# A change to a kernel

A Trainium2 kernel in raw Bass for eight cores. Each change is traced through the code before it is run; then its result is given, and at the end why.

## The inputs

From the reference program:

~~~python
kernel_name = 'mk_recurrent_d1_jaxref_1024_1e9bef'
~~~

The reference program's inputs, by name, type and shape, before any split over the cores:

~~~text
L0_attn_x: float32 [16, 2048, 1024]
L0_attn_Wq: float32 [1024, 1024]
L0_attn_Wk: float32 [1024, 1024]
L0_attn_Wv: float32 [1024, 2048]
L0_attn_Wg: float32 [1024, 2048]
L0_attn_Wo: float32 [2048, 1024]
L0_attn_gn_weight: float32 [512]
L0_ffn_w_gate: int32 [3072, 1024]
L0_ffn_w_up: int32 [3072, 1024]
L0_ffn_w_down: int32 [1024, 3072]
~~~

## The kernel

This version passes the check below.

~~~python
import numpy as np
import ml_dtypes
import concourse.bass as bass
import concourse.mybir as mybir
from concourse.bass_utils import run_bass_kernel_spmd
BF = ml_dtypes.bfloat16
F32 = mybir.dt.float32
BF16 = mybir.dt.bfloat16
I32 = mybir.dt.int32
AF = mybir.ActivationFunctionType
ALU = mybir.AluOpType
NCORE = 8
SEQ = 2
T = 2048
D = 1024
H = 4
DV = 512
KC = D // 128
HID = 3072
HM = HID // 128
NB = 4
NCH = 16
EPS = 1e-5
Q127 = 1.0 / 127.0
SQRT2 = 1.4142135623730951
MAGIC = float(0x5F3759DF)
GAMMAS = [1.0 - 2.0 ** (-5.0 - h) for h in range(H)]
GC = [g ** 128 for g in GAMMAS]
class Sem:
    def __init__(self, nc, name):
        self.h = nc.alloc_semaphore(name)
        self.n = 0
class Lane:
    def __init__(self):
        self.q = []
        self.seen = {}
    def wait(self, *toks):
        for tok in toks:
            if tok is None:
                continue
            sem, v = tok
            if v <= 0 or self.seen.get(sem, 0) >= v:
                continue
            self.seen[sem] = v
            self.q.append((None, sem, v))
    def do(self, fn, sem=None, k=1):
        self.q.append((fn, sem, k))
        if sem is None:
            return None
        sem.n += k
        return (sem, sem.n)
    def replay(self, eng):
        for fn, sem, k in self.q:
            if fn is None:
                eng.wait_ge(sem.h, k)
            else:
                ins = fn(eng)
                if sem is not None:
                    ins.then_inc(sem.h, k)
def _host_consts():
    f = np.arange(128, dtype=np.float64)
    inv_freq = 1.0 / (10000.0 ** (2.0 * f / 256.0))
    ang = np.outer(inv_freq, np.arange(T, dtype=np.float64))
    cosb = np.cos(ang).astype(BF)
    sinb = np.sin(ang).astype(BF)
    j = np.arange(128)
    idm = np.zeros((128, 256), dtype=np.float64)
    idm[:, 0:128] = np.eye(128)
    idm[:, 128:256] = (j[None, :] >= j[:, None])
    sml = np.zeros((128, 8), dtype=np.float64)
    for h in range(H):
        sml[:, h] = GAMMAS[h] ** (127.0 - j)
        c = GAMMAS[h] ** (j + 1.0) / 16.0
        sml[:, 4 + h] = 1024.0 * EPS / (c * c)
    return cosb, sinb, idm.astype(BF), sml.astype(np.float32)
def build_nc():
    nc = bass.Bass("TRN2", target_bir_lowering=False)
    DT = nc.dram_tensor
    x_d = DT("x", [SEQ * T, D], F32, kind="ExternalInput")
    wq_d = DT("wq", [H, 128, 2048], F32, kind="ExternalInput")
    wk_d = DT("wk", [H, 128, 2048], F32, kind="ExternalInput")
    wv_d = DT("wv", [H, 128, 4096], F32, kind="ExternalInput")
    wg_d = DT("wgt", [H, 128, 4096], F32, kind="ExternalInput")
    wo_d = DT("wo", [128, 16 * D], F32, kind="ExternalInput")
    gn_d = DT("gn", [128, 4], F32, kind="ExternalInput")
    fgw_d = DT("fgw", [HM, 128, D], I32, kind="ExternalInput")
    fuw_d = DT("fuw", [HM, 128, D], I32, kind="ExternalInput")
    fdw_d = DT("fdw", [128, HM * D], I32, kind="ExternalInput")
    cos_d = DT("cosb", [128, T], BF16, kind="ExternalInput")
    sin_d = DT("sinb", [128, T], BF16, kind="ExternalInput")
    idm_d = DT("idm", [128, 256], BF16, kind="ExternalInput")
    sml_d = DT("sml", [128, 8], F32, kind="ExternalInput")
    wgu_bf = DT("wgu_bf", [HM, 128, 2048], BF16, kind="Internal")
    og_sp = DT("og_sp", [SEQ * NCH, 128, 2048], BF16, kind="Internal")
    out_d = DT("out", [SEQ * T, D], F32, kind="ExternalOutput")
    base = (nc.sbuf_base + 31) // 32 * 32
    room = (nc.sbuf_usable_end - base) // 32 * 32
    nc.alloc_sbuf_tensor("arena", [128, room // 2], BF16)
    pos = [base]
    def at(name, cols, dt, offset):
        return nc.alloc_sbuf_tensor_at(name, [128, cols], dt, offset=offset)
    def take(nbytes):
        o = pos[0]
        pos[0] += (nbytes + 31) // 32 * 32
        assert pos[0] <= base + room, (pos[0], base + room)
        return o
    def new(name, cols, dt):
        return at(name, cols, dt, take(cols * (4 if dt == F32 else 2)))
    cos_sb = new("cos_sb", T, BF16)
    sin_sb = new("sin_sb", T, BF16)
    idm_sb = new("idm_sb", 256, BF16)
    sml_sb = new("sml_sb", 8, F32)
    gn_sb = new("gn_sb", 4, F32)
    ss_sb = new("ss_sb", 4, F32)
    st_sb = new("st_sb", 2 * 12, F32)
    mv_sb = new("mv_sb", 2 * 2, F32)
    nl_sb = new("nl_sb", 2 * 4, F32)
    nr_sb = new("nr_sb", 4 * 4, F32)
    xnT = new("xnT", KC * T, BF16)
    o_wo = take(32768)
    wo_sb = at("wo_sb", 16 * D, BF16, o_wo)
    xa = at("xa", 8 * D, F32, o_wo)
    r1 = take(24576)
    wgu = at("wgu", 6 * 2048, BF16, r1)
    r2 = take(49152)
    wd_sb = at("wd_sb", HM * D, BF16, r2)
    WB = []
    for nm, o in (("A", r1), ("B", r2), ("C", r2 + 24576)):
        WB.append((at("wq" + nm, 2048, BF16, o), at("wk" + nm, 2048, BF16, o + 4096),
                   at("wv" + nm, 4096, BF16, o + 8192), at("wg" + nm, 4096, BF16, o + 16384)))
    r3 = take(24576)
    hT = at("hT", HM * 512, BF16, r3)
    BL = []
    for i in range(2):
        o = r3 + 12288 * i
        BL.append((at(f"qT{i}", 1024, BF16, o), at(f"kT{i}", 1024, BF16, o + 2048),
                   at(f"vt{i}", 2048, BF16, o + 4096), at(f"gg{i}", 2048, BF16, o + 8192)))
    z1 = take(8192)
    ogl = at("ogl", 2 * 2048, BF16, z1)
    Sb = [at("S0", 1024, BF16, z1), at("S1", 1024, BF16, z1 + 2048)]
    eraw = at("eraw", 2 * 1024, BF16, z1 + 4096)
    z2 = take(8192)
    ropeA = at("ropeA", 1024, BF16, z2)
    ropeB = at("ropeB", 1024, BF16, z2 + 2048)
    og = at("og", 2 * 512, BF16, z2 + 4096)
    st0 = at("st0", 4 * 12, F32, z2 + 6144)
    mv0 = at("mv0", 4 * 2, F32, z2 + 6400)
    nl0 = at("nl0", 20, F32, z2 + 6464)
    z3 = take(4096)
    ogst = at("ogst", 4 * 512, BF16, z3)
    ox = [at("ox0", D, F32, z3), at("ox1", D, F32, z2), at("ox2", D, F32, z2 + 4096)]
    z4 = take(4096)
    g2 = at("g2", D, F32, z4)
    atm = at("atm", 2 * 128, BF16, z4)
    ktok = at("ktok", 2 * 256, BF16, z4 + 512)
    dump = at("dump", 512, BF16, z4 + 1536)
    sg = new("sg", 3 * 512, BF16)
    xl = new("xl", 2 * D, F32)
    xn = new("xn", 2 * D, BF16)
    ring = [nc.alloc_psum_tensor(f"R{i}", [128, 512], F32) for i in range(3)]
    OA = nc.alloc_psum_tensor("OA", [128, 1024], F32)
    U = nc.alloc_psum_tensor("U", [128, 1024], F32)
    X = nc.alloc_psum_tensor("X", [128, 1024], BF16)
    S = {n: Sem(nc, n) for n in (
        "pe act dve poolc const wo0 "
        "xl0 xl1 xa0 xa1 xa2 xa3 xa4 xa5 xa6 xa7 ox0 ox1 ox2 st0 st1 st2 "
        "ogs0 ogs1 ogs2 ogs3 ogl0 ogl1 cs0 cs1 cs2 cs3 "
        "wgu0 wgu1 wgu2 wgu3 wgu4 wgu5 wdb wdc pc0 pc1 pc2 pc3 "
        "wqA wkA wvA wgA wqB wkB wvB wgB wqC wkC wvC wgC").split()}
    PE, ACT, DVE, POOL, SP = Lane(), Lane(), Lane(), Lane(), Lane()
    sPE, sACT, sDVE, sPC = S["pe"], S["act"], S["dve"], S["poolc"]
    def dma(lane, sem, out, in_):
        return lane.do(lambda e: e.dma_start(out=out, in_=in_), sem, 16)
    ring_free = [None] * 3
    ring_i = [0]
    free = {"X": None, "U": None, ("O", 0): None, ("O", 1): None}
    g2_free = [None]
    w_tok = {}
    w_use = [None] * 3
    xn_tok, xn_tile = {}, {}
    xl_tok, xl_free = [None] * 2, [None] * 2
    xn_free = [None] * 2
    blk_free = [dict(q=None, k=None, v=None, g=None) for _ in range(2)]
    rope_tok, v_tok, g_tok = {}, {}, {}
    rope_last = [None]
    eraw_free = [None] * 2
    t_const = [None]
    def consts():
        c = S["const"]
        for o_, i_ in ((idm_sb, idm_d), (sml_sb, sml_d), (gn_sb, gn_d)):
            t_const[0] = dma(SP, c, o_[:, :], i_[:, :])
    cs_tok = [None] * NB
    def cs_load(n):
        for o_, i_ in ((cos_sb, cos_d), (sin_sb, sin_d)):
            cs_tok[n] = dma(SP, S[f"cs{n}"], o_[:, n * 512:(n + 1) * 512], i_[:, n * 512:(n + 1) * 512])
    def rsqrt16(lane, sem, tok, v, y, a, z):
        lane.wait(tok)
        t = lane.do(lambda e: e.tensor_scalar(out=y.bitcast(I32), in0=v.bitcast(I32), scalar1=-0.5,
                                              scalar2=MAGIC, op0=ALU.mult, op1=ALU.add), sem)
        for p, q, c in ((y, z, -3.0), (z, y, -12.0)):
            lane.wait(t)
            t = lane.do(lambda e, p=p: e.tensor_scalar(out=a, in0=p, scalar1=p, scalar2=v,
                                                       op0=ALU.mult, op1=ALU.mult), sem)
            lane.wait(t)
            t = lane.do(lambda e, p=p, q=q, c=c: e.tensor_scalar(out=q, in0=a, scalar1=c, scalar2=p,
                                                                 op0=ALU.add, op1=ALU.mult), sem)
        return t
    def ln_load(s, t):
        b = t % 2
        SP.wait(xl_free[b])
        row = s * T + t * 128
        xl_tok[b] = dma(SP, S[f"xl{b}"], xl[:, b * D:(b + 1) * D], x_d[row:row + 128, :])
    def ln_norm(s, t):
        b = t % 2
        xs = xl[:, b * D:(b + 1) * D]
        DVE.wait(xl_tok[b])
        DVE.do(lambda e: e.bn_stats(out=st_sb[:, b * 12:b * 12 + 6], in_=xs[:, 0:512]))
        t0 = DVE.do(lambda e: e.bn_stats(out=st_sb[:, b * 12 + 6:b * 12 + 12], in_=xs[:, 512:1024]), sDVE)
        DVE.wait(t0)
        t1 = DVE.do(lambda e: e.bn_aggr(out=mv_sb[:, b * 2:b * 2 + 2], in_=st_sb[:, b * 12:b * 12 + 12]), sDVE)
        DVE.wait(t1)
        v_ = nl_sb[:, b * 4:b * 4 + 1]
        t2 = DVE.do(lambda e: e.tensor_scalar(out=v_, in0=mv_sb[:, b * 2 + 1:b * 2 + 2],
                                              scalar1=256.0, scalar2=256.0 * EPS, op0=ALU.mult, op1=ALU.add), sDVE)
        t2 = rsqrt16(DVE, sDVE, t2, v_, nl_sb[:, b * 4 + 1:b * 4 + 2], nl_sb[:, b * 4 + 2:b * 4 + 3],
                     nl_sb[:, b * 4 + 3:b * 4 + 4])
        DVE.wait(t2, xn_free[b])
        t3 = DVE.do(lambda e: e.tensor_scalar(out=xn[:, b * D:(b + 1) * D], in0=xs,
                                              scalar1=mv_sb[:, b * 2:b * 2 + 1],
                                              scalar2=nl_sb[:, b * 4 + 1:b * 4 + 2],
                                              op0=ALU.subtract, op1=ALU.mult), sDVE)
        xl_free[b] = t3
        return t3
    xa_tok, xa_free = [None] * 8, [None] * 8
    def xa_load(t):
        q = t % 8
        SP.wait(xa_free[q])
        xa_tok[q] = dma(SP, S[f"xa{q}"], xa[:, q * D:(q + 1) * D], x_d[t * 128:(t + 1) * 128, :])
    st_last = [None] * 4
    def ln0_stats(t):
        c = t % 4
        xs = xa[:, (t % 8) * D:(t % 8 + 1) * D]
        DVE.wait(xa_tok[t % 8], st_last[c])
        DVE.do(lambda e: e.bn_stats(out=st0[:, c * 12:c * 12 + 6], in_=xs[:, 0:512]))
        t0 = DVE.do(lambda e: e.bn_stats(out=st0[:, c * 12 + 6:c * 12 + 12], in_=xs[:, 512:1024]), sDVE)
        DVE.wait(t0)
        st_last[c] = DVE.do(lambda e: e.bn_aggr(out=mv0[:, c * 2:c * 2 + 2],
                                                in_=st0[:, c * 12:c * 12 + 12]), sDVE)
    def ln0_chain(c0, m):
        v, y, z, a, nb = (nl0[:, o + c0:o + c0 + m] for o in (0, 4, 8, 12, 16))
        mv = mv0[:, 2 * c0:2 * (c0 + m)].rearrange("p (t w) -> p w t", w=2)
        DVE.wait(st_last[c0 + m - 1])
        t = DVE.do(lambda e: e.tensor_scalar(out=v, in0=mv[:, 1, :], scalar1=256.0, scalar2=256.0 * EPS,
                                             op0=ALU.mult, op1=ALU.add), sDVE)
        DVE.wait(t)
        t = DVE.do(lambda e: e.tensor_scalar(out=y.bitcast(I32), in0=v.bitcast(I32), scalar1=-0.5,
                                             scalar2=MAGIC, op0=ALU.mult, op1=ALU.add), sDVE)
        for p, q, k in ((y, z, -3.0), (z, y, -12.0)):
            DVE.wait(t)
            t = DVE.do(lambda e, p=p: e.tensor_mul(out=a, in0=p, in1=p), sDVE)
            DVE.wait(t)
            t = DVE.do(lambda e: e.tensor_mul(out=a, in0=a, in1=v), sDVE)
            DVE.wait(t)
            t = DVE.do(lambda e, p=p, q=q, k=k: e.scalar_tensor_tensor(out=q, in0=a, scalar=k, in1=p,
                                                                       op0=ALU.add, op1=ALU.mult), sDVE)
        DVE.wait(t)
        return DVE.do(lambda e: e.scalar_tensor_tensor(out=nb, in0=mv[:, 0, :], scalar=-1.0, in1=y,
                                                       op0=ALU.mult, op1=ALU.mult), sDVE)
    def ln0_apply(t, t_chain):
        c, b = t % 4, t % 2
        xs = xa[:, (t % 8) * D:(t % 8 + 1) * D]
        dst = xn[:, b * D:(b + 1) * D]
        if b == 0:
            DVE.wait(t_chain, xn_free[b])
            tok = DVE.do(lambda e: e.tensor_scalar(out=dst, in0=xs, scalar1=mv0[:, c * 2:c * 2 + 1],
                                                   scalar2=nl0[:, 4 + c:5 + c],
                                                   op0=ALU.subtract, op1=ALU.mult), sDVE)
        else:
            ACT.wait(t_chain, xn_free[b])
            tok = ACT.do(lambda e: e.activation(out=dst, in_=xs, func=AF.Identity, scale=nl0[:, 4 + c:5 + c],
                                                bias=nl0[:, 16 + c:17 + c]), sACT)
        xa_free[t % 8] = tok
        st_last[c] = tok
        return tok
    def ln_trans(s, t, t_norm):
        b = t % 2
        PE.wait(t_const[0], t_norm, free["X"])
        def tr(e):
            for k in range(KC):
                ins = e.transpose(X[:, k * 128:(k + 1) * 128],
                                  xn[:, b * D + k * 128:b * D + (k + 1) * 128], idm_sb[:, 0:128])
            return ins
        t_pe = PE.do(tr, sPE)
        xn_free[b] = t_pe
        ACT.wait(t_pe)
        dst = xnT[:, :].rearrange("p (k t) -> p k t", k=KC)[:, :, t * 128:(t + 1) * 128]
        src = X[:, :].rearrange("p (k t) -> p k t", k=KC)
        t_ev = ACT.do(lambda e: e.copy(out=dst, in_=src), sACT)
        free["X"] = t_ev
        xn_tok[(s, t // 4)] = xn_tile[(s, t)] = t_ev
    def group(mm, *toks):
        r = ring_i[0] % 3
        ring_i[0] += 1
        PE.wait(ring_free[r], *toks)
        def go(e):
            for k in range(KC):
                l, m = mm(k)
                ins = e.matmul(ring[r][:, :], l, m, start=(k == 0), stop=(k == KC - 1))
            return ins
        return r, PE.do(go, sPE)
    def g_qk(s, bi, which, d):
        h, n = bi // 4, bi % 4
        wi = (0, 1, 2, 1)[h]
        w = WB[wi][which]
        r, tok = group(lambda k: (w[:, k * 256 + d * 128:k * 256 + (d + 1) * 128],
                                  xnT[:, k * T + n * 512:k * T + (n + 1) * 512]),
                       w_tok[(s, h, which)], xn_tok[(s, n)])
        e0 = which * 1024 + d * 512
        ACT.wait(tok, eraw_free[which])
        t_ev = ACT.do(lambda e: e.copy(out=eraw[:, e0:e0 + 512], in_=ring[r][:, :]), sACT)
        ring_free[r] = t_ev
        if d == 1:
            rope(s, bi, which, t_ev)
    def rope(s, bi, which, t_ev):
        n, sl = bi % 4, bi % 2
        er = eraw[:, which * 1024:(which + 1) * 1024].rearrange("p (d t) -> p d t", d=2)
        c_ = cos_sb[:, n * 512:(n + 1) * 512].unsqueeze(1).to_broadcast([128, 2, 512])
        s_ = sin_sb[:, n * 512:(n + 1) * 512].unsqueeze(1).to_broadcast([128, 2, 512])
        A3 = ropeA[:, :].rearrange("p (d t) -> p d t", d=2)
        B3 = ropeB[:, :].rearrange("p (d t) -> p d t", d=2)
        dst = BL[sl][which]
        DVE.wait(cs_tok[n], t_ev, rope_last[0])
        DVE.do(lambda e: e.tensor_mul(out=A3, in0=er, in1=c_))
        t1 = DVE.do(lambda e: e.tensor_mul(out=B3, in0=er, in1=s_), sDVE)
        eraw_free[which] = t1
        DVE.wait(t1, blk_free[sl]["q" if which == 0 else "k"])
        DVE.do(lambda e: e.tensor_sub(out=dst[:, 0:512], in0=ropeA[:, 0:512], in1=ropeB[:, 512:1024]))
        rope_tok[(s, bi, which)] = DVE.do(
            lambda e: e.tensor_add(out=dst[:, 512:1024], in0=ropeA[:, 512:1024], in1=ropeB[:, 0:512]), sDVE)
        rope_last[0] = rope_tok[(s, bi, which)]
    def g_vg(s, bi, which, cc):
        h, n, sl = bi // 4, bi % 4, bi % 2
        wi = (0, 1, 2, 1)[h]
        w = WB[wi][which]
        t0 = n * 512 + cc * 128
        r, tok = group(lambda k: (xnT[:, k * T + t0:k * T + t0 + 128], w[:, k * 512:(k + 1) * 512]),
                       w_tok[(s, h, which)], xn_tile[(s, 4 * n + cc)])
        dst = BL[sl][which][:, cc * 512:(cc + 1) * 512]
        if which == 2:
            ACT.wait(t_const[0], tok, blk_free[sl]["v"])
            t_ev = ACT.do(lambda e: e.activation(out=dst, in_=ring[r][:, :], func=AF.Identity,
                                                 scale=sml_sb[:, h:h + 1]), sACT)
            v_tok[(s, bi, cc)] = t_ev
        else:
            ACT.wait(tok, blk_free[sl]["g"])
            t_ev = ACT.do(lambda e: e.activation(out=dst, in_=ring[r][:, :], func=AF.Silu), sACT)
            g_tok[(s, bi, cc)] = t_ev
        ring_free[r] = t_ev
        if which == 3 and cc == 3:
            w_use[wi] = tok
    def proj(s, bi, g):
        if g < 4:
            g_qk(s, bi, g // 2, g % 2)
        else:
            g_vg(s, bi, 2 if g < 8 else 3, g % 4)
    class Ret:
        def __init__(self, s):
            self.s = s
            self.m, self.kt, self.u, self.o, self.st, self.sq, self.og, self.ogt, self.r = (
                {} for _ in range(9))
            self.store = [ox_free[0]] * 4
            self.og_room = ox_free[2]
        def where(self, i):
            h, c = i // 16, i % 16
            bi = h * 4 + c // 4
            return h, c, bi, c % 4, bi % 2
        def at_kt(self, i):
            h, c, bi, cc, sl = self.where(i)
            qT, kT = BL[sl][0], BL[sl][1]
            r = ring_i[0] % 3
            ring_i[0] += 1
            PE.wait(rope_tok[(self.s, bi, 0)], rope_tok[(self.s, bi, 1)], ring_free[r])
            def sc(e):
                for d in range(2):
                    o = d * 512 + cc * 128
                    ins = e.matmul(ring[r][:, 0:128], kT[:, o:o + 128], qT[:, o:o + 128],
                                   start=(d == 0), stop=(d == 1))
                return ins
            t_at = PE.do(sc, sPE)
            DVE.wait(t_const[0], t_at, self.o.get(i - 2))
            a = (i % 2) * 128
            self.m[i] = DVE.do(lambda e: e.scalar_tensor_tensor(
                out=atm[:, a:a + 128], in0=ring[r][:, 0:128], scalar=float(1.0 / GC[h]),
                in1=idm_sb[:, 128:256], op0=ALU.mult, op1=ALU.mult), sDVE)
            ring_free[r] = self.m[i]
            if c == 15:
                return
            PE.wait(t_const[0], free["X"])
            def kt(e):
                for d in range(2):
                    o = d * 512 + cc * 128
                    ins = e.transpose(X[:, d * 128:(d + 1) * 128], kT[:, o:o + 128], idm_sb[:, 0:128])
                return ins
            t_kt = PE.do(kt, sPE)
            ACT.wait(t_kt, self.u.get(i - 2), g2_free[0])
            b = (i % 2) * 256
            self.kt[i] = ACT.do(lambda e: e.copy(out=ktok[:, b:b + 256], in_=X[:, 0:256]), sACT)
            free["X"] = self.kt[i]
        def upd(self, i):
            h, c, bi, cc, sl = self.where(i)
            if c == 15:
                return
            vt = BL[sl][2]
            b = (i % 2) * 256
            PE.wait(self.kt[i], v_tok[(self.s, bi, cc)], free["U"])
            def um(e):
                for d in range(2):
                    ins = e.matmul(U[:, d * 512:(d + 1) * 512], ktok[:, b + d * 128:b + (d + 1) * 128],
                                   vt[:, cc * 512:(cc + 1) * 512], start=True, stop=True)
                return ins
            self.u[i] = PE.do(um, sPE)
            DVE.wait(self.u[i], self.o.get(i - 1))
            dst, src = Sb[(c + 1) % 2], Sb[c % 2]
            if c == 0:
                self.st[i + 1] = DVE.do(lambda e: e.tensor_copy(out=dst[:, :], in_=U[:, :]), sDVE)
            else:
                DVE.wait(self.st[i])
                self.st[i + 1] = DVE.do(lambda e: e.scalar_tensor_tensor(
                    out=dst[:, :], in0=src[:, :], scalar=float(GC[h]), in1=U[:, :],
                    op0=ALU.mult, op1=ALU.add), sDVE)
            free["U"] = self.st[i + 1]
        def out(self, i):
            h, c, bi, cc, sl = self.where(i)
            qT, vt = BL[sl][0], BL[sl][2]
            a = (i % 2) * 128
            ob = (i % 2) * 512
            PE.wait(self.m[i], v_tok[(self.s, bi, cc)], free["O", i % 2])
            if c > 0:
                PE.wait(self.st[i])
            def om(e):
                ins = e.matmul(OA[:, ob:ob + 512], atm[:, a:a + 128], vt[:, cc * 512:(cc + 1) * 512],
                               start=True, stop=(c == 0))
                if c > 0:
                    for d in range(2):
                        o = d * 512 + cc * 128
                        ins = e.matmul(OA[:, ob:ob + 512], qT[:, o:o + 128],
                                       Sb[c % 2][:, d * 512:(d + 1) * 512], start=False, stop=(d == 1))
                return ins
            self.o[i] = PE.do(om, sPE)
            ACT.wait(self.o[i], self.og.get(i - 4), self.sq.get(i - 1))
            self.sq[i] = ACT.do(lambda e: e.activation(
                out=dump[:, :], in_=OA[:, ob:ob + 512], func=AF.Square, scale=SQRT2,
                accum_out=ss_sb[:, i % 4:i % 4 + 1]), sACT)
            q = i % 4
            POOL.wait(t_const[0], self.sq[i], self.og.get(i - 4))
            v_ = nr_sb[:, 4 * q:4 * q + 1]
            t = POOL.do(lambda e: e.tensor_scalar(
                out=v_, in0=ss_sb[:, q:q + 1], scalar1=sml_sb[:, 4 + h:5 + h], scalar2=None,
                op0=ALU.add), sPC)
            self.r[i] = rsqrt16(POOL, sPC, t, v_, nr_sb[:, 4 * q + 1:4 * q + 2],
                                nr_sb[:, 4 * q + 2:4 * q + 3], nr_sb[:, 4 * q + 3:4 * q + 4])
            if cc == 3:
                for w in "qkv":
                    blk_free[sl][w] = self.o[i]
            for f in paced.get((self.s, i), ()):
                f()
        def gate(self, i):
            h, c, bi, cc, sl = self.where(i)
            gg = BL[sl][3]
            q = i % 4
            DVE.wait(self.r[i], g_tok[(self.s, bi, cc)], self.ogt.get(i - 2), self.og_room)
            b = (i % 2) * 512
            self.og[i] = DVE.do(lambda e: e.scalar_tensor_tensor(
                out=og[:, b:b + 512], in0=OA[:, b:b + 512], scalar=nr_sb[:, 4 * q + 1:4 * q + 2],
                in1=gg[:, cc * 512:(cc + 1) * 512], op0=ALU.mult, op1=ALU.mult), sDVE)
            free["O", i % 2] = self.og[i]
            if cc == 3:
                blk_free[sl]["g"] = self.og[i]
        def og_t(self, i):
            h, c, bi, cc, sl = self.where(i)
            b = (i % 2) * 512
            PE.wait(self.og[i], free["X"])
            def tr(e):
                for j in range(4):
                    ins = e.transpose(X[:, j * 128:(j + 1) * 128], og[:, b + j * 128:b + (j + 1) * 128],
                                      idm_sb[:, 0:128])
                return ins
            self.ogt[i] = PE.do(tr, sPE)
            q = i % 4
            ACT.wait(self.ogt[i], self.store[q])
            t_ev = ACT.do(lambda e: e.copy(out=ogst[:, q * 512:(q + 1) * 512], in_=X[:, 0:512]), sACT)
            free["X"] = t_ev
            SP.wait(t_ev)
            self.store[q] = dma(SP, S[f"ogs{q}"], og_sp[self.s * NCH + c, :, h * 512:(h + 1) * 512],
                                ogst[:, q * 512:(q + 1) * 512])
        def slot(self, j):
            i, part = j // 3, j % 3
            if self.s == 0 and j < 4:
                if j == 1:
                    self.at_kt(0)
                elif j == 2:
                    self.upd(0)
                    self.at_kt(1)
                elif j == 3:
                    self.out(0)
                    self.upd(1)
                return
            if part == 0:
                if 0 <= i - 2 < 64:
                    self.og_t(i - 2)
                if 0 <= i < 64:
                    self.upd(i)
            elif part == 1:
                if 0 <= i + 1 < 64:
                    self.at_kt(i + 1)
                if 0 <= i - 1 < 64:
                    self.gate(i - 1)
            else:
                if 0 <= i < 64:
                    self.out(i)
    w_src = ((wq_d, "wq"), (wk_d, "wk"), (wv_d, "wv"), (wg_d, "wg"))
    def w_load(s, h, which):
        wi = (0, 1, 2, 1)[h]
        src, p = w_src[which]
        POOL.wait(w_use[wi])
        w_tok[(s, h, which)] = dma(POOL, S[p + "ABC"[wi]], WB[wi][which][:, :], src[h, :, :])
    pc_tok = [None] * 4
    def precast(m, up):
        q = m // 6
        pc_tok[q] = dma(POOL, S[f"pc{q}"], wgu_bf[m, :, up * 1024:(up + 1) * 1024], (fgw_d, fuw_d)[up][m, :, :])
    wo_tok = [None]
    def wo_load(q):
        POOL.wait(*xa_free)
        wo_tok[0] = dma(POOL, S["wo0"], wo_sb[:, q * 4096:(q + 1) * 4096], wo_d[:, q * 4096:(q + 1) * 4096])
    def wo_scale():
        POOL.wait(wo_tok[0], t_const[0])
        for k in range(16):
            wo_tok[0] = POOL.do(lambda e, k=k: e.tensor_scalar(
                out=wo_sb[:, k * D:(k + 1) * D], in0=wo_sb[:, k * D:(k + 1) * D],
                scalar1=gn_sb[:, k % 4:k % 4 + 1], scalar2=2.0, op0=ALU.mult, op1=ALU.mult), sPC)
    def wd_load(q):
        POOL.wait(w_use[1] if q < 4 else w_use[2])
        wd_tok[q // 4] = dma(POOL, S["wdb" if q < 4 else "wdc"], wd_sb[:, 3 * q * D:(3 * q + 3) * D],
                             fdw_d[:, 3 * q * D:(3 * q + 3) * D])
    paced = {}
    def pace(s, first, fns):
        for n, f in enumerate(fns):
            paced.setdefault((s, first + n), []).append(f)
    for s_ in range(SEQ):
        for h_, first in ((1, 0), (2, 12), (3, 32)):
            pace(s_, first, [lambda s_=s_, h_=h_, w=w: w_load(s_, h_, w) for w in range(4)])
        pace(s_, 48, [lambda q=q: wd_load(q) for q in range(4, 8)])
    pieces = [lambda m=m, up=up: precast(m, up) for m in range(HM) for up in range(2)]
    pace(0, 4, pieces[0:8])
    pace(0, 16, [lambda q=q: wo_load(q) for q in range(4)])
    pace(0, 20, pieces[8:20])
    pace(0, 36, pieces[20:48])
    wgu_tok = [None] * 6
    wgu_free = [None] * 6
    wd_tok = {}
    h_tok = {}
    sg_free = [None] * 3
    f_last = [None]
    n_wgu = [0]
    def wgu_load(m):
        q = n_wgu[0] % 6
        n_wgu[0] += 1
        SP.wait(wgu_free[q], pc_tok[m // 6])
        wgu_tok[q] = dma(SP, S[f"wgu{q}"], wgu[:, q * 2048:(q + 1) * 2048], wgu_bf[m, :, :])
    def gate_up(s, b, m, up):
        q = m % 6
        w0 = q * 2048 + up * 1024
        r, tok = group(lambda k: (wgu[:, w0 + k * 128:w0 + (k + 1) * 128],
                                  xnT[:, k * T + b * 512:k * T + (b + 1) * 512]),
                       wgu_tok[q], xn_tok[(s, b)])
        g0 = (m % 3) * 512
        if not up:
            ACT.wait(tok, sg_free[m % 3])
            t_ev = ACT.do(lambda e: e.activation(out=sg[:, g0:g0 + 512], in_=ring[r][:, :],
                                                 func=AF.Silu, scale=Q127), sACT)
            ring_free[r] = t_ev
            h_tok["g", m] = t_ev
        else:
            wgu_free[q] = tok
            DVE.wait(tok, h_tok["g", m], f_last[0])
            if b == 0:
                DVE.wait(*(blk_free[m // 12][w] for w in "qkvg"))
            t_ev = DVE.do(lambda e: e.tensor_mul(out=hT[:, m * 512:(m + 1) * 512], in0=sg[:, g0:g0 + 512],
                                                 in1=ring[r][:, :]), sDVE)
            ring_free[r] = t_ev
            sg_free[m % 3] = t_ev
            h_tok[m] = t_ev
        return tok
    ogl_tok, ogl_free = [None] * 2, [None] * 2
    ox_tok, ox_free = [None] * 3, [None] * 3
    def ogl_load(s, t, ret):
        q = t % 2
        SP.wait(ogl_free[q], *ret.store)
        ogl_tok[q] = dma(SP, S[f"ogl{q}"], ogl[:, q * 2048:(q + 1) * 2048], og_sp[s * NCH + t, :, :])
    def ox_load(s, t):
        q = t % 3
        row = s * T + t * 128
        SP.wait(ox_free[q])
        ox_tok[q] = dma(SP, S[f"ox{q}"], ox[q][:, :], x_d[row:row + 128, :])
    def tile_out(s, b, tt):
        t = b * 4 + tt
        PE.wait(free["U"], wd_tok[0], wd_tok[1])
        n_last = [None]
        def fm(e, k):
            for n in range(2):
                ins = e.matmul(U[:, n * 512:(n + 1) * 512],
                               hT[:, k * 512 + tt * 128:k * 512 + (tt + 1) * 128],
                               wd_sb[:, k * D + n * 512:k * D + (n + 1) * 512],
                               start=(k == 0), stop=(k == HM - 1))
            return ins
        for k in range(HM):
            PE.wait(h_tok[k])
            n_last[0] = PE.do(lambda e, k=k: fm(e, k), sPE if k == HM - 1 else None)
        t_f = n_last[0]
        f_last[0] = t_f
        ACT.wait(t_f, g2_free[0])
        t_g = ACT.do(lambda e: e.activation(out=g2[:, :], in_=U[:, :], func=AF.Silu,
                                            scale=Q127 * Q127), sACT)
        free["U"] = t_g
        PE.wait(ogl_tok[t % 2], wo_tok[0], free["O", 0], free["O", 1])
        def sm(e):
            for k in range(16):
                for n in range(2):
                    ins = e.matmul(OA[:, n * 512:(n + 1) * 512],
                                   ogl[:, (t % 2) * 2048 + k * 128:(t % 2) * 2048 + (k + 1) * 128],
                                   wo_sb[:, k * D + n * 512:k * D + (n + 1) * 512],
                                   start=(k == 0), stop=(k == 15))
            return ins
        t_s = PE.do(sm, sPE)
        ogl_free[t % 2] = t_s
        DVE.wait(t_s, t_g)
        t_m = DVE.do(lambda e: e.tensor_mul(out=g2[:, :], in0=g2[:, :], in1=OA[:, :]), sDVE)
        free["O", 0] = free["O", 1] = t_m
        DVE.wait(t_m, ox_tok[t % 3])
        t_a = DVE.do(lambda e: e.tensor_add(out=ox[t % 3][:, :], in0=ox[t % 3][:, :], in1=g2[:, :]), sDVE)
        g2_free[0] = t_a
        SP.wait(t_a)
        row = s * T + t * 128
        ox_free[t % 3] = dma(SP, S[f"st{t % 3}"], out_d[row:row + 128, :], ox[t % 3][:, :])
        return t_f, t_s
    xa_load(0)
    xa_load(1)
    w_load(0, 0, 2)
    w_load(0, 0, 3)
    consts()
    xa_load(2)
    xa_load(3)
    w_load(0, 0, 0)
    w_load(0, 0, 1)
    SP.wait(w_tok[(0, 0, 2)])
    cs_load(0)
    for t in range(4, 8):
        xa_load(t)
    pend = []
    ln_tok = {}
    for t0 in (0, 2):
        for t in (t0, t0 + 1):
            ln0_stats(t)
        tc_ = ln0_chain(t0, 2)
        for t in (t0, t0 + 1):
            ln_tok[t] = ln0_apply(t, tc_)
            if t < 2:
                ln_trans(0, t, ln_tok[t])
    for n in range(1, NB):
        cs_load(n)
    def ln0_step(bi, g):
        t = 4 * (bi + 1)
        if g < 4:
            ln0_stats(t + g)
            if g == 3:
                ln_tok["c"] = ln0_chain(0, 4)
        elif g in (4, 7):
            for u in range(2):
                tt = t + u + (2 if g == 7 else 0)
                ln_tok[tt] = ln0_apply(tt, ln_tok["c"])
                if tt + 4 < NCH:
                    xa_load(tt + 4)
        elif g in (5, 6, 8, 9):
            tt = t + (5, 6, 8, 9).index(g)
            ln_trans(0, tt, ln_tok[tt])
    for s in range(SEQ):
        ret = Ret(s)
        for bi in range(16):
            for n, g in enumerate((4, 5, 6, 7, 8, 9, 10, 11, 0, 1, 2, 3) if s == 0 and bi == 0 else range(12)):
                if s == 0 and bi < 3:
                    if bi == 0 and n in (2, 3):
                        ln_trans(0, n, ln_tok[n])
                    ln0_step(bi, n)
                ret.slot((bi - 1) * 12 + n)
                proj(s, bi, g)
                if s == 1 and bi == 0 and g == 2 and pend:
                    ln_trans(1, *pend.pop())
            if bi == 13:
                for q in range(6):
                    wgu_free[q] = w_use[0]
                n_wgu[0] = 0
                for m in range(6):
                    wgu_load(m)
        for q in range(4):
            wd_load(q)
        for b in range(NB):
            for m in range(HM):
                for up in range(2):
                    if b == 0:
                        ret.slot(180 + 2 * m + up)
                    gate_up(s, b, m, up)
                    if m == 1 and up == 1 and pend:
                        ln_trans(s + 1, *pend.pop())
                if m + 6 < HM:
                    wgu_load(m + 6)
                if s == 0 and b == 0 and m == 7:
                    wo_scale()
                if m == 18:
                    if b == 0:
                        ogl_free[0] = ogl_free[1] = ret.o[63]
                        SP.wait(rope_tok[(s, 15, 0)], rope_tok[(s, 15, 1)], *ret.store)
                    ogl_load(s, 4 * b, ret)
                    ogl_load(s, 4 * b + 1, ret)
                    ox_load(s, 4 * b)
                    if s + 1 < SEQ:
                        if b == 0:
                            ln_load(s + 1, 0)
                            ln_load(s + 1, 1)
            if b < NB - 1:
                for m in range(6):
                    wgu_load(m)
            elif s + 1 < SEQ:
                w_use[0] = wgu_free[5]
                for which in range(4):
                    w_load(s + 1, 0, which)
            for tt in range(4):
                t = 4 * b + tt
                if tt < 3:
                    ox_load(s, t + 1)
                t_f, t_s = tile_out(s, b, tt)
                if tt < 2:
                    ogl_load(s, t + 2, ret)
                if s + 1 < SEQ:
                    if pend:
                        ln_trans(s + 1, *pend.pop())
                    pend.append((t, ln_norm(s + 1, t)))
                    if t + 2 < NCH:
                        ln_load(s + 1, t + 2)
        if s + 1 < SEQ:
            for i in range(2):
                blk_free[i] = dict(q=f_last[0], k=f_last[0], v=f_last[0], g=f_last[0])
            eraw_free[0] = eraw_free[1] = t_s
            w_use[1] = w_use[2] = f_last[0]
            DVE.wait(ox_free[1])
    SP.wait(*ox_free)
    with nc.Block() as blk:
        @blk.sync
        def _(e):
            SP.replay(e)
        @blk.tensor
        def _(e):
            PE.replay(e)
        @blk.scalar
        def _(e):
            ACT.replay(e)
        @blk.vector
        def _(e):
            DVE.replay(e)
        @blk.gpsimd
        def _(e):
            POOL.replay(e)
    return nc
_NC_CACHE = None
def kernel(L0_attn_x, L0_attn_Wq, L0_attn_Wk, L0_attn_Wv, L0_attn_Wg,
           L0_attn_Wo, L0_attn_gn_weight, L0_ffn_w_gate, L0_ffn_w_up,
           L0_ffn_w_down):
    global _NC_CACHE
    f32 = lambda a: np.asarray(a, dtype=np.float32)
    i32 = lambda a: np.asarray(a, dtype=np.int32)
    C = np.ascontiguousarray
    x = f32(L0_attn_x)
    def heads(w, n):
        return C(f32(w).reshape(KC, 128, H, n).transpose(2, 1, 0, 3).reshape(H, 128, KC * n))
    wq, wk = heads(L0_attn_Wq, 256), heads(L0_attn_Wk, 256)
    wv, wg = heads(L0_attn_Wv, 512), heads(L0_attn_Wg, 512)
    wo = C(f32(L0_attn_Wo).reshape(16, 128, D).transpose(1, 0, 2).reshape(128, 16 * D))
    gn = C(f32(L0_attn_gn_weight).reshape(4, 128).T)
    def ffn(w):
        return C(i32(w).reshape(HM, 128, KC, 128).transpose(0, 3, 2, 1).reshape(HM, 128, D))
    fgw, fuw = ffn(L0_ffn_w_gate), ffn(L0_ffn_w_up)
    fdw = C(i32(L0_ffn_w_down).T.reshape(HM, 128, D).transpose(1, 0, 2).reshape(128, HM * D))
    cosb, sinb, idm, sml = _host_consts()
    if _NC_CACHE is None:
        _NC_CACHE = build_nc()
    nc = _NC_CACHE
    in_maps = []
    for c in range(NCORE):
        in_maps.append({
            "x": C(x[c * SEQ:(c + 1) * SEQ].reshape(SEQ * T, D)),
            "wq": wq, "wk": wk, "wv": wv, "wgt": wg, "wo": wo, "gn": gn,
            "fgw": fgw, "fuw": fuw, "fdw": fdw,
            "cosb": cosb, "sinb": sinb, "idm": idm, "sml": sml,
        })
    res = run_bass_kernel_spmd(nc, in_maps, core_ids=list(range(NCORE)))
    outs = [r["out"].reshape(SEQ, T, D) for r in res.results]
    return np.concatenate(outs, axis=0)
~~~

## The check

Each version is built for the chip and then run in the instruction-level simulator with its race detector on. The run must end, and the outputs must be finite and agree with the reference within bounds. A version can fail by a data race, a semaphore race, a deadlock, NaN or inf, wrong values, a read of memory that it has not written, or a refusal by the build. The simulator fills memory that was never written with NaN and refuses most reads of bytes that still belong to an earlier tile.

## Change 1, to the kernel above

~~~diff
--- before.py
+++ after.py
@@ -162,7 +162,7 @@
     U = nc.alloc_psum_tensor("U", [128, 1024], F32)
     X = nc.alloc_psum_tensor("X", [128, 1024], BF16)
     S = {n: Sem(nc, n) for n in (
-        "pe act dve poolc const wo0 "
+        "pe act dve poolc const gn wo0 "
         "xl0 xl1 xa0 xa1 xa2 xa3 xa4 xa5 xa6 xa7 ox0 ox1 ox2 st0 st1 st2 "
         "ogs0 ogs1 ogs2 ogs3 ogl0 ogl1 cs0 cs1 cs2 cs3 "
         "wgu0 wgu1 wgu2 wgu3 wgu4 wgu5 wdb wdc pc0 pc1 pc2 pc3 "
@@ -185,10 +185,12 @@
     rope_last = [None]
     eraw_free = [None] * 2
     t_const = [None]
+    gn_tok = [None]
     def consts():
-        c = S["const"]
-        for o_, i_ in ((idm_sb, idm_d), (sml_sb, sml_d), (gn_sb, gn_d)):
-            t_const[0] = dma(SP, c, o_[:, :], i_[:, :])
+        for o_, i_ in ((idm_sb, idm_d), (sml_sb, sml_d)):
+            t_const[0] = dma(SP, S["const"], o_[:, :], i_[:, :])
+    def gn_load():
+        gn_tok[0] = dma(SP, S["gn"], gn_sb[:, :], gn_d[:, :])
     cs_tok = [None] * NB
     def cs_load(n):
         for o_, i_ in ((cos_sb, cos_d), (sin_sb, sin_d)):
@@ -495,15 +497,27 @@
                                 ogst[:, q * 512:(q + 1) * 512])
         def slot(self, j):
             i, part = j // 3, j % 3
-            if self.s == 0 and j < 4:
-                if j == 1:
-                    self.at_kt(0)
-                elif j == 2:
-                    self.upd(0)
-                    self.at_kt(1)
-                elif j == 3:
-                    self.out(0)
-                    self.upd(1)
+            if self.s == 0 and j < 0:
+                return
+            u = j % 12 if self.s == 0 and j < 18 else -1
+            if u == 10:
+                self.gate(i - 1)
+                return
+            if u in (0, 1, 2, 3):
+                if u == 0 and i >= 2:
+                    self.og_t(i - 2)
+                elif u == 1:
+                    self.at_kt(i)
+                    if i:
+                        self.gate(i - 1)
+                elif u == 2:
+                    self.upd(i)
+                    self.at_kt(i + 1)
+                elif u == 3:
+                    self.out(i - 1)
+                    if i >= 2:
+                        self.og_t(i - 2)
+                    self.upd(i)
                 return
             if part == 0:
                 if 0 <= i - 2 < 64:
@@ -519,42 +533,46 @@
                 if 0 <= i < 64:
                     self.out(i)
     w_src = ((wq_d, "wq"), (wk_d, "wk"), (wv_d, "wv"), (wg_d, "wg"))
-    def w_load(s, h, which):
+    def w_load(s, h, which, j):
         wi = (0, 1, 2, 1)[h]
         src, p = w_src[which]
         POOL.wait(w_use[wi])
-        w_tok[(s, h, which)] = dma(POOL, S[p + "ABC"[wi]], WB[wi][which][:, :], src[h, :, :])
+        w_tok[(s, h, which)] = dma(POOL, S[p + "ABC"[wi]], WB[wi][which][:, j * 1024:(j + 1) * 1024],
+                                   src[h, :, j * 1024:(j + 1) * 1024])
+    def w_pieces(s, h):
+        return [(s, h, w, j) for w in (2, 3, 0, 1) for j in range(4 if w > 1 else 2)]
     pc_tok = [None] * 4
     def precast(m, up):
         q = m // 6
         pc_tok[q] = dma(POOL, S[f"pc{q}"], wgu_bf[m, :, up * 1024:(up + 1) * 1024], (fgw_d, fuw_d)[up][m, :, :])
     wo_tok = [None]
-    def wo_load(q):
+    def wo_load(k):
         POOL.wait(*xa_free)
-        wo_tok[0] = dma(POOL, S["wo0"], wo_sb[:, q * 4096:(q + 1) * 4096], wo_d[:, q * 4096:(q + 1) * 4096])
+        wo_tok[0] = dma(POOL, S["wo0"], wo_sb[:, k * D:(k + 1) * D], wo_d[:, k * D:(k + 1) * D])
     def wo_scale():
-        POOL.wait(wo_tok[0], t_const[0])
+        POOL.wait(wo_tok[0], gn_tok[0])
         for k in range(16):
             wo_tok[0] = POOL.do(lambda e, k=k: e.tensor_scalar(
                 out=wo_sb[:, k * D:(k + 1) * D], in0=wo_sb[:, k * D:(k + 1) * D],
                 scalar1=gn_sb[:, k % 4:k % 4 + 1], scalar2=2.0, op0=ALU.mult, op1=ALU.mult), sPC)
-    def wd_load(q):
-        POOL.wait(w_use[1] if q < 4 else w_use[2])
-        wd_tok[q // 4] = dma(POOL, S["wdb" if q < 4 else "wdc"], wd_sb[:, 3 * q * D:(3 * q + 3) * D],
-                             fdw_d[:, 3 * q * D:(3 * q + 3) * D])
+    def wd_load(m):
+        up = m // 12
+        POOL.wait(w_use[1 + up])
+        wd_tok[up] = dma(POOL, S["wdc" if up else "wdb"], wd_sb[:, m * D:(m + 1) * D], fdw_d[:, m * D:(m + 1) * D])
     paced = {}
-    def pace(s, first, fns):
+    def pace(s, first, last, fns):
         for n, f in enumerate(fns):
-            paced.setdefault((s, first + n), []).append(f)
+            paced.setdefault((s, first + n * (last - first + 1) // len(fns)), []).append(f)
     for s_ in range(SEQ):
-        for h_, first in ((1, 0), (2, 12), (3, 32)):
-            pace(s_, first, [lambda s_=s_, h_=h_, w=w: w_load(s_, h_, w) for w in range(4)])
-        pace(s_, 48, [lambda q=q: wd_load(q) for q in range(4, 8)])
+        for h_, first, last in ((1, 0, 7), (2, 16, 23), (3, 30, 37)):
+            pace(s_, first, last, [lambda a=a: w_load(*a) for a in w_pieces(s_, h_)])
+        pace(s_, 46, 61, [lambda m=m: wd_load(m) for m in range(12, 24)])
     pieces = [lambda m=m, up=up: precast(m, up) for m in range(HM) for up in range(2)]
-    pace(0, 4, pieces[0:8])
-    pace(0, 16, [lambda q=q: wo_load(q) for q in range(4)])
-    pace(0, 20, pieces[8:20])
-    pace(0, 36, pieces[20:48])
+    pace(0, 8, 15, pieces[0:16])
+    pace(0, 24, 29, pieces[16:28])
+    pace(0, 30, 37, pieces[28:32])
+    pace(0, 38, 45, [lambda k=k: wo_load(k) for k in range(16)])
+    pace(0, 46, 61, pieces[32:48])
     wgu_tok = [None] * 6
     wgu_free = [None] * 6
     wd_tok = {}
@@ -644,65 +662,77 @@
         ox_free[t % 3] = dma(SP, S[f"st{t % 3}"], out_d[row:row + 128, :], ox[t % 3][:, :])
         return t_f, t_s
     xa_load(0)
-    xa_load(1)
-    w_load(0, 0, 2)
-    w_load(0, 0, 3)
     consts()
-    xa_load(2)
-    xa_load(3)
-    w_load(0, 0, 0)
-    w_load(0, 0, 1)
-    SP.wait(w_tok[(0, 0, 2)])
+    for t in range(1, 4):
+        xa_load(t)
+    POOL.wait(xa_tok[2])
+    for a_ in w_pieces(0, 0):
+        w_load(*a_)
+    SP.wait(w_tok[(0, 0, 0)])
     cs_load(0)
     for t in range(4, 8):
         xa_load(t)
+    gn_load()
+    ln_tok = {}
+    def ln0_pair(t):
+        ln0_stats(t)
+        ln0_stats(t + 1)
+        t_c = ln0_chain(t % 4, 2)
+        ln_tok[t] = ln0_apply(t, t_c)
+        ln_tok[t + 1] = ln0_apply(t + 1, t_c)
     pend = []
-    ln_tok = {}
-    for t0 in (0, 2):
-        for t in (t0, t0 + 1):
-            ln0_stats(t)
-        tc_ = ln0_chain(t0, 2)
-        for t in (t0, t0 + 1):
-            ln_tok[t] = ln0_apply(t, tc_)
-            if t < 2:
-                ln_trans(0, t, ln_tok[t])
-    for n in range(1, NB):
-        cs_load(n)
-    def ln0_step(bi, g):
+    ln0_pair(0)
+    ln_trans(0, 0, ln_tok[0])
+    ln_trans(0, 1, ln_tok[1])
+    ln0_pair(2)
+    cs_load(1)
+    for t in range(8, 12):
+        xa_load(t)
+    def ln0_step(bi, n):
         t = 4 * (bi + 1)
-        if g < 4:
-            ln0_stats(t + g)
-            if g == 3:
+        if bi == 0:
+            if n in (2, 3):
+                ln_trans(0, n, ln_tok[n])
+            elif n in (8, 10):
+                ln0_pair(t + n - 8)
+            if n > 9:
+                ln_trans(0, t + n - 10, ln_tok[t + n - 10])
+            return
+        if bi == 1 and n in (1, 2):
+            ln_trans(0, 5 + n, ln_tok[5 + n])
+        if bi == 3:
+            return
+        if n == 0:
+            cs_load(bi + 1)
+        if n < 4:
+            ln0_stats(t + n)
+            if n == 3:
                 ln_tok["c"] = ln0_chain(0, 4)
-        elif g in (4, 7):
+        elif n in (4, 7):
             for u in range(2):
-                tt = t + u + (2 if g == 7 else 0)
+                tt = t + u + (2 if n == 7 else 0)
                 ln_tok[tt] = ln0_apply(tt, ln_tok["c"])
                 if tt + 4 < NCH:
                     xa_load(tt + 4)
-        elif g in (5, 6, 8, 9):
-            tt = t + (5, 6, 8, 9).index(g)
+        elif n in (5, 6, 8, 9):
+            tt = t + (5, 6, 8, 9).index(n)
             ln_trans(0, tt, ln_tok[tt])
     for s in range(SEQ):
         ret = Ret(s)
         for bi in range(16):
-            for n, g in enumerate((4, 5, 6, 7, 8, 9, 10, 11, 0, 1, 2, 3) if s == 0 and bi == 0 else range(12)):
+            for n, g in enumerate((4, 5, 6, 7, 8, 9, 10, 11, 0, 1, 2, 3) if s == 0 and bi < 2 else range(12)):
                 if s == 0 and bi < 3:
-                    if bi == 0 and n in (2, 3):
-                        ln_trans(0, n, ln_tok[n])
                     ln0_step(bi, n)
                 ret.slot((bi - 1) * 12 + n)
                 proj(s, bi, g)
                 if s == 1 and bi == 0 and g == 2 and pend:
                     ln_trans(1, *pend.pop())
-            if bi == 13:
-                for q in range(6):
-                    wgu_free[q] = w_use[0]
-                n_wgu[0] = 0
-                for m in range(6):
-                    wgu_load(m)
-        for q in range(4):
-            wd_load(q)
+            if bi >= 10:
+                if bi == 10:
+                    for q in range(6):
+                        wgu_free[q] = w_use[0]
+                    n_wgu[0] = 0
+                wgu_load(bi - 10)
         for b in range(NB):
             for m in range(HM):
                 for up in range(2):
@@ -713,7 +743,10 @@
                         ln_trans(s + 1, *pend.pop())
                 if m + 6 < HM:
                     wgu_load(m + 6)
-                if s == 0 and b == 0 and m == 7:
+                if b == 0 and 1 <= m < 13:
+                    POOL.wait(h_tok["g", m])
+                    wd_load(m - 1)
+                if s == 0 and b == 0 and m == 13:
                     wo_scale()
                 if m == 18:
                     if b == 0:
@@ -731,8 +764,8 @@
                     wgu_load(m)
             elif s + 1 < SEQ:
                 w_use[0] = wgu_free[5]
-                for which in range(4):
-                    w_load(s + 1, 0, which)
+                for a_ in w_pieces(s + 1, 0):
+                    w_load(*a_)
             for tt in range(4):
                 t = 4 * b + tt
                 if tt < 3:
~~~

### Trace

1. The diff in order.
- A new semaphore "gn"; `consts()` keeps two loads (idm, sml) and `gn_load()` fills gn_sb.
- `slot` gets a new warm-up for s=0, j<18, touching X, U, OA, atm, ktok.
- `w_load` takes a piece index j of 1024 columns; `w_pieces` lists 2 or 4 pieces per weight.
- `wo_load(k)` moves D columns; `wo_scale` waits on `gn_tok`; `wd_load(m)` moves one D block on "wdb" or "wdc".
- `pace` spreads pieces over first..last, with new ranges.
- The prologue is reordered; `ln0_pair` is added; `ln0_step` gets a separate branch for bi 0 and touches xn, xa, mv0, nl0, X.
- Blocks 0 and 1 of s=0 run V and G before Q and K.
- `wgu_load(0..5)` moves to bi 10..15; `wd_load(0..11)` moves into b=0, m=1..12, behind `POOL.wait(h_tok["g", m])`; `wo_scale` moves to m=13.

2. const and gn. `t_const[0]` now stands at 32 after two loads, and both land before any waiter passes. The only reader of gn_sb is `wo_scale`, which has `POOL.wait(wo_tok[0], gn_tok[0])` at 16 from one DMA. Several loads on one semaphore are safe here because the waits ask for the whole sum. Closed by that line.

3. Weight pieces. Is a token read while only some pieces are counted? For h=1 the pieces are paced at i=0..7, and out(7) is at j=23, in bi=2; the first use is bi=4. For h=2, out(23) is j=71, bi=6; use at bi=8. For h=3, out(37) is j=113, bi=10; use at bi=12. So `w_tok` holds the full count (32 or 64 more) at each use. Overwrites: h=3 starts at out(30), j=92, bi=8, when `w_use[1] = tok` of bi 7 stands. Nothing is left open there.

4. wd, wo and precast. `wd_load(12)` is paced at i=46, j=140, bi=12; `w_use[2]` was set at bi=11. `wd_load(0..11)` comes after bi=15, so `w_use[1]` is h=3's. Block m starts at byte 2048·m, so m=12 starts at 24576, exactly region C. wo pieces are paced 38..45 and wait on all of `xa_free`, set by tiles 8..15 in bi 1 and 2. Precast quarter 0 is pieces 0..11, paced within 8..15 (by bi=6); `wgu_load` starts at bi=10. The last piece is emitted at out(61), j=185, that is m=2 of b=0, before `wgu_load(18)` at m=12. These all hold.

5. Does `POOL.wait(h_tok["g", m])` close a cycle? The token is emitted by `gate_up(s, b, m, 0)` just above. Every wait in the program names a token already emitted, and each engine replays in emission order, so emission order itself is a valid order. No deadlock arises from the printed lines.

6. Warm-up slots by hand. j<0 returns. j=1 at_kt(0); j=2 upd(0), at_kt(1); j=3 out(0), upd(1); j=4 at_kt(2), gate(0); j=5 out(1); j=6 og_t(0), upd(2); j=7 at_kt(3), gate(1); j=8 out(2); j=9 og_t(1), upd(3); j=10 gate(2); j=11 out(3); j=12 og_t(2); j=13 at_kt(4), gate(3); j=14 upd(4), at_kt(5); j=15 out(4), og_t(3), upd(5); j=16 at_kt(6), gate(4); j=17 out(5). Each i gets each part once, and at_kt(4) follows bi=1's ropes, emitted at n=9 and n=11 of that block. No key is missing.

7. xa and tables. The prologue loads tiles 0..7, then 8..11 after `xa_free[0..3]` are set by the pairs 0 and 2. `xa_load(12)` comes at bi=1, n=4, after the apply of tile 4. cs 1 is loaded in the prologue, cs 2 at bi=1 and cs 3 at bi=2, each before its rope. Closed.

8. `ln0_step` in bi=0, with the two xn halves (half t%2). Prologue: pair 0 fills both halves, transposes 0 and 1 empty them, pair 2 fills them. n=2, 3: transposes 2 and 3 set `xn_free[0]` and `xn_free[1]`. n=8: `ln0_pair(4)` writes tile 4 to half 0 (DVE) and tile 5 to half 1 (ACT). n=9: nothing. n=10: the branch `elif n in (8, 10): ln0_pair(t + n - 8)` runs pair 6. Only after it does `if n > 9: ln_trans(0, t + n - 10, ...)` emit the transpose of tile 4.

9. What guards pair 6? `DVE.wait(t_chain, xn_free[b])`: `xn_free[0]` is still the transpose of tile 2, as the transpose of tile 4 has not been emitted. So DVE's write of tile 6 into xn half 0 does not wait for any read of tile 4.

10. Might the other side order them? The transpose of tile 4 has `PE.wait(t_const[0], t_norm, free["X"])`: t_norm is the apply of tile 4, and free["X"] is the eviction of tile 3. The PE groups before it (n=8, 9) wait on ring evictions by ACT, on weights and on `xn_tok[(0, 0)]`; none names DVE's apply of tile 6. Slots are silent in bi=0, as j<0. So the PE read and the DVE write of the same 1024 columns are unordered. The Trainium skill describes the engines as parallel processors joined only by semaphores, and calls unsynchronised access to the same memory a hazard.

11. Half 1 likewise: ACT's apply of tile 7 is emitted before the transpose of tile 5, guarded only by transpose 3. The transpose of tile 5 waits for the eviction of tile 4, which ACT issues after that apply, so it would read tile 7's data. Tiles 4 and 5 of xnT would then hold tiles 6 and 7, which is also a wrong value.

12. Blocks 1 and 2: apply 8, 9 at n=4, transposes at 5, 6, apply 10, 11 at n=7, transposes at 8, 9. That order is sound; so are the late transposes 6 and 7 at bi=1, n=1, 2, used by V at n=2 and n=3. The fault is confined to bi=0, n=10.

13. Weighing. The unordered pair on xn half 0 exists on every schedule and occurs early, in block 0 of the first sequence; the wrong values would show only when outputs are compared. With the race detector on, the forecast is that a data race between DVE's write of tile 6 and PE's read of tile 4 is reported first.

Verdict before the run: it fails with a data race (chance of passing: 3 in 100).

### Result

The version failed with a data race.

~~~text
RaceCondition: Single-core race (core 0)
WRITE(xn_99) without proper synchronization with prior op READ(xn_99) which is PE instruction #113, but this WRITE is only synchronized with PE instructions through #112.
Prior Instruction I-1120 :  PE Matmult out=[dt.bfloat16@X_set:[[1024, 128], [1, 128]]] in=[dt.bfloat16@idm_sb_45_set:[[256, 128], [1, 128]], dt.bfloat16@xn_99_set:[[2048, 128], [1, 128]]] start_tensor_calc=True stop_tensor_calc=True is_transpose=True tile_size=(128, 128) tile_position=(0, 0) 
Current Instruction I-15695 : DVE TensorScalarPtr out=[dt.bfloat16@xn_99_set:[[2048, 128], [1, 1024]]] in=[dt.float32@xa_55_set+6144:[[8192, 128], [1, 1024]], dt.float32@mv0_87_set+4:[[8, 128], [1, 1]], dt.float32@nl0_88_set+6:[[20, 128], [1, 1]]] op0=AluOpType.subtract reverse0=False op1=AluOpType.mult reverse1=False apply_transpose=False is_tensor_scalar_addr=False is_scalar_tensor_tensor=False is_tensor_tensor_scan=False negate_second_output=False  update:S[dve]++1
~~~

## Trying a fix

Steps 8 to 11 of the trace found this fault. The DVE write reads `xa` at +6144, tile 6. PE #113 is tile 4's first transpose, emitted afterwards. `ln_trans` for tiles 4 and 5 must set `xn_free` before `ln0_pair` refills both halves of `xn`.

~~~diff
--- before.py
+++ after.py
@@ -694,8 +694,10 @@
             if n in (2, 3):
                 ln_trans(0, n, ln_tok[n])
-            elif n in (8, 10):
-                ln0_pair(t + n - 8)
+            elif n == 8:
+                ln0_pair(t)
             if n > 9:
                 ln_trans(0, t + n - 10, ln_tok[t + n - 10])
+            if n == 11:
+                ln0_pair(t + 2)
             return
         if bi == 1 and n in (1, 2):
~~~

Tiles 4 and 5 are transposed at n=10 and n=11, and only then does `ln0_pair(6)` take `xn_free[0]` and `xn_free[1]` from those transposes. Tiles 6 and 7 are still applied before their transposes in block 1, and `ln0_stats(8)` follows with `st_last` set. The remaining risk is a second fault hidden behind the first, in the warm-up slots or the paced loads; a recount of their tokens shows none, so a pass is likely. Chance of passing: 88 in 100.

The patched version passed the check.

The run confirms that the order at n=10 was the fault and that no second one stops the check; the patched version was not run on a chip. The patch cures the fault. It gives up one slot of lead: `ln0_pair` of tiles 6 and 7 is emitted at n=11, not n=10. Transposes at n=9 and n=10, both before a pair kept at n=10, would also supply the order, untested.

## Why change 1 failed

The rule is from the code: in `ln0_apply`, the guard on reuse of an xn half is `DVE.wait(t_chain, xn_free[b])`, or its ACT twin, and `xn_free[b]` changes only when `ln_trans` is emitted. Before the change, the transposes at n=5, 6 stood between the applies at n=4 and n=7.

The fault would also be real on a chip (not run): the Trainium skill's architecture page calls unsynchronised access to the same memory a real hazard, and ACT's order makes the transpose of tile 5 read tile 7's data.

The trace in hindsight. Steps 8 to 10 decided it, and they hold.

Step 11 is false in part: "Tiles 4 and 5 of xnT would then hold tiles 6 and 7". That is sure only for tile 5, whose transpose waits for an ACT eviction issued after tile 7's apply. Nothing orders tile 4's transpose against tile 6's apply, and the message names the read as the prior instruction.

Step 11's second fault, on half 1, is absent from the patched version, since its transpose of tile 5 comes before the apply of tile 7. That version's pass also agrees with the closings of steps 2 to 7 and 12.

To carry over. When a change moves the refill of a reused buffer, or the read that releases it, check that the read of the buffer's current contents is emitted first, because a stored release token taken earlier names the read of the contents before them.
